# A change to a kernel

A Trainium2 kernel in raw Bass. Each change is traced through the code before it is run; then its result is given, and at the end why.

## The inputs

From the reference program:

~~~python
kernel_name = 'mk_macaron_d1_jaxref_r8_7f8258'
~~~

The reference program's inputs, by name, type and shape:

~~~text
L0_attn_x: float32 [8, 512, 128]
L0_attn_Wq: float32 [128, 1024]
L0_attn_Wk: float32 [128, 1024]
L0_attn_Wv: float32 [128, 1024]
L0_attn_Wo: float32 [1024, 128]
L0_ffn_gate_weight: float32 [32, 128]
L0_ffn_gate_bias: float32 [32]
L0_ffn_w_gate: float32 [32, 128, 64]
L0_ffn_w_up: float32 [32, 128, 64]
L0_ffn_w_down: float32 [32, 64, 128]
L0_ffn_shared_w_gate: float32 [128, 64]
L0_ffn_shared_w_up: float32 [128, 64]
L0_ffn_shared_w_down: float32 [64, 128]
L0_ffn_anchor_w_gate: float32 [16, 128, 32]
L0_ffn_anchor_w_up: float32 [16, 128, 32]
L0_ffn_anchor_w_down: float32 [16, 32, 128]
~~~

## The kernel

This version passes the check below. Parts that the changes do not touch are left out, as marked.

~~~python
from contextlib import ExitStack
import numpy as np
import concourse.bass as bass
from concourse import mybir
ALU = mybir.AluOpType
ACT = mybir.ActivationFunctionType
AX = mybir.AxisListType
F32 = mybir.dt.float32
F32R = mybir.dt.float32r
BF16 = mybir.dt.bfloat16
U32 = mybir.dt.uint32
P = 128
TB = 4
CH = TB * P
E, G, TOPK, MI = 32, 4, 6, 64
EG = E // G
L, AI = 16, 32
ROWS = E + L
NSPREAD = 4
SPREAD_TILES = (E * MI + L * AI) // P
HT = (E * MI + L * AI + MI + P - 1) // P
H, DK = 16, 64
LAG = 3
NEG = -1.0e30
EPS = 1e-5
HP = H // 2
KB_OFF = [0, 4 * P, 7 * P, 9 * P]
PW = TB * (TB + 1) // 2 * P
PT_BLOCKS = [(i, kb, q) for i in (0, 1) for kb in range(TB) for q in range(kb, TB)]
PT_GROUPS = [PT_BLOCKS[0:8], PT_BLOCKS[8:16], PT_BLOCKS[16:20]]
NPT = len(PT_GROUPS)
SMALL = 7 * P + E + TB * G * G
W_GROUPS = 3
GT = HT // W_GROUPS
def constants():
    ident = np.eye(P, dtype=np.float32)
    mask = np.where(np.arange(P)[None, :] > np.arange(P)[:, None], NEG, 0.0)
    halves = [np.tile(m[i * DK:(i + 1) * DK], (2, 1)) for m in (ident, mask) for i in (0, 1)]
    halves = halves[0:2] + [halves[2], halves[2], halves[3], halves[3]]
    iota = np.broadcast_to(np.arange(E, dtype=np.float32)[None, :], (P, E))
    tie = np.broadcast_to((np.arange(G)[None, :] < np.arange(G)[:, None]), (P, TB, G, G))
    small = np.concatenate([ident, *halves, iota, tie.reshape(P, -1)], 1)
    return small.astype(np.float32)
def build(nc, x_in, wg_in, wu_in, wd_in, gate_in, bias_in, wq_in, wk_in, wv_in, wo_in,
          small_in, cw_rows, out):
    T = x_in.shape[0]
    NT = T // P
    NC = T // CH
    HC = HT * P
    ctx = ExitStack()
    with ctx:
        def sb(name, shape, dt=F32):
            return ctx.enter_context(nc.sbuf_tensor(name, shape, dt))
        def sb_shared(name, shape, dt=F32):
            with nc.sbuf_tensor(name, shape, dt) as t:
                return t
        def sem(name):
            return ctx.enter_context(nc.semaphore(name))
# ... lines 59 to 77 left out
        NZ = 5
        z = [work[:, i * CH:(i + 1) * CH] for i in range(5, 5 + NZ)]
        spread = work[:, 10 * CH:].rearrange("p (k c) -> p k c", k=NSPREAD)
        prob = work[:, 0:4 * PW].rearrange("p (r i c) -> p r i c", r=2, i=2)
        values = [work[:, 10 * CH:].rearrange("p (t d) -> p t d", t=TB),
                  sb("values", [P, TB, CH])[:, :, :]]
        x = sb("x", [P, NT, P])
        bn = sb("bn", [P, TB, 6])
        mean_var = sb("mean_var", [P, TB, 2])
        mean = sb("mean", [P, NT])
        var_eps = sb("var_eps", [P, NT])
        std = sb("std", [P, NT])
        rstd0 = sb("rstd0", [P, NT])
        newton = sb("newton", [P, NT])
        pool_pace = sb("pool_pace", [P, 2 * TB])
        pace = sb("pace", [P, 1])
        rstd = sb("rstd", [P, NT])
        xn = sb("xn", [P, TB, P])
        xT_parts = [sb(f"xT_{n}", [P, 2 * CH], F32R) for n in ("hi", "lo")]
        score = sb("score", [P, TB, E])
        sc = sb("sc", [P, TB, E])
# ... lines 99 to 106 left out
        top = sb("top", [P, TB, 8])
        topi = sb("topi", [P, TB, 8], U32)
        topf = sb("topf", [P, TB, 8])
        onehot = sb("onehot", [P, TB, E, TOPK])
# ... lines 111 to 123 left out
        nmax = sb("nmax", [P, 2, 2, TB])
        rsum = sb("rsum", [P, 2, 2, TB])
        rrec = sb("rrec", [P, 2, 2, TB])
        pairs = [ctx.enter_context(nc.psum_tensor(f"banks{i}", [P, 2, 512], F32)) for i in range(4)]
        bank = [pairs[i // 2][:, i % 2, :] for i in range(8)]
        psG, psU, psY, psM = bank[0:3], bank[3:6], bank[6], bank[7]
        psS = pairs[0:2]
        psT, psA, psO = pairs[2], bank[6], bank[7]
        names = """consts_loaded attn_w_loaded
            stat_dve stat_act stat_rows stat_bn
            xn_ready xT_ps xT_sb logits_ps sigmoid_done route cwT_ps cwT_sb xT_hi xT_lo
            gate_up_ps cw_stored silu_done gated_done z_done z_hi z_lo down_ps
            y_evac yT_ps x_added
            aw_hi aw_lo
            a_xn a_xT_ps a_xT_hi a_xT_lo a_xres
            q_ps k_ps v_ps q_hi q_lo k_hi k_lo v_sb s_ps max_done exp_done rec_done norm_done
            pT_ps pT_act pT_dve ctx_ps ctx_sb out_ps outT_sb outT_ps out_added stored""".split()
        s = {n: sem("s_" + n) for n in names}
        x_loads = [sem(f"s_x_load{c}") for c in range(NC)]
# ... lines 143 to 147 left out
        def f32(ap):
            return ap.bitcast(F32)
        def mm3(pe, o, w, m, start, stop):
            pe.matmul(o, w[0], m[0], start=start, stop=False, skip_group_check=True)
            pe.matmul(o, w[0], m[1], start=False, stop=False, skip_group_check=True)
            return pe.matmul(o, w[1], m[0], start=False, stop=stop, skip_group_check=True)
        def of_chunk(ring, c, o=0, w=CH):
            if isinstance(c, int):
                return ring[:, (c % 2) * CH + o:(c % 2) * CH + o + w]
            return ring[:, bass.ds((c % 2) * CH + o, w)]
        def tiles(g, j):
            return g * HT + j + 1
        def two_ago(g, j):
            return g * HT + (j - 1 if j > 1 else -j)
        def spread_count(g, j):
            return 16 * (g * (SPREAD_TILES // NSPREAD) + j // NSPREAD + 1)
        def part_slot(j):
            return j % 4 if j < HT - 1 else 4
        def part_slot_free(g, j):
            return tiles(g, j) - (HT if j == HT - 1 else 4 if j > 3 else 5)
        ROUTE = 37
        def pair(b, p):
            return b * HP + p
        def ahead(b, p, d):
            return b + (p + d) // HP, (p + d) % HP
        def score_banks(p, u):
            return psS[(3 * p + u) % 2]
        def transposed(p, g, h=slice(0, 2)):
            n = len(PT_GROUPS[g])
            dst = pT[:, p % 2, 8 * g * P:(8 * g + n) * P].rearrange("p (k h c) -> p k h c", h=2, c=DK)
            src = psT[:, h, 0:n * DK].rearrange("p h (k c) -> p k h c", c=DK)
            return dst[:, :, h, :], src
        STD = [(0, 1, 1), (1, 2, 2), (2, NC, NC), (0, NC - 1, 2 * NC - 1), (NC - 1, NC, 2 * NC),
               (0, NC - 1, 3 * NC - 1), (NC - 1, NC, 3 * NC)]
        XT, LOGITS, YT, CWT = 2, 5, 8, 18
        SPLIT_LAST = 1, 2
        AW_SLOT = 11
        @block.sync
        def _(sp):
            def load_group(sp, k):
                cols = slice(k * GT * P, (k + 1) * GT * P)
                for w, src in enumerate((wg_in, wu_in)):
                    sp.dma_start(stage[:, k % 2, w, :], src[:, cols]).then_inc(w_loads[k], 16)
                sp.dma_start(wd[:, cols], wd_in[:, cols]).then_inc(w_loads[k], 16)
            def load_x(sp, c):
                sp.dma_start(x[:, c * TB:(c + 1) * TB, :],
                             x_in[c * CH:(c + 1) * CH, :].rearrange("(t p) d -> p t d", p=P)) \
                    .then_inc(x_loads[c], 16)
# ... lines 196 to 204 left out
            for k in range(2, W_GROUPS):
                sp.wait_ge(wsplit[k - 2], 2)
                load_group(sp, k)
            def spread_weights(g, first, store=None, after_attention=False):
                sp.wait_ge(s["cwT_sb"], g + 1)
                rows = cw_rows[bass.ds((g % 2) * ROWS, ROWS), :] if not isinstance(g, int) else \
                    cw_rows[(g % 2) * ROWS:(g % 2 + 1) * ROWS, :]
                sp.dma_start(rows, cwT[:, :]).then_inc(s["cw_stored"], 16)
# ... lines 213 to 215 left out
                for j in range(SPREAD_TILES):
                    if not (first and j < NSPREAD):
                        sp.wait_ge(s["z_done"], g * HT + j + 1 - NSPREAD - (1 if j < NSPREAD else 0))
                    n = P // (MI if j < E * MI // P else AI)
                    row = j * 2 if j < E * MI // P else E + (j - E * MI // P) * n
                    row = (g % 2) * ROWS + row
                    src = cw_rows[row:row + n, :] if isinstance(g, int) else \
                        cw_rows[bass.ds(row, n), :]
                    sp.dma_start(spread[:, j % NSPREAD, :],
# ... lines 225 to 228 left out
            def store_chunk(c):
                sp.wait_ge(s["x_added"], (c + NC) + 1)
                sp.dma_start(out[bass.ds(c * CH, CH), :].rearrange("(t p) d -> p t d", p=P),
                             x[:, bass.ds(c * TB, TB), :]).then_inc(s["stored"], 16)
            spread_weights(0, True)
            for k in range(W_GROUPS):
# ... lines 235 to 248 left out
        def _(pe):
            def to_columns(dst, src, n=TB):
                for t in range(n):
                    m = pe.transpose(dst[:, t * P:(t + 1) * P], src[:, t, :], ident)
                return m
            def prep_xT(g):
                pe.wait_ge(s["xn_ready"], g + 1)
                to_columns(psM, xn).then_inc(s["xT_ps"], 1)
            def logits(g, ps, xT):
                pe.wait_ge(s["xT_hi"], g + 1)
                for t in range(TB):
                    m = pe.matmul(ps[:, t * E:(t + 1) * E], xT[:, t * P:(t + 1) * P], gate_w[:, :],
                                  start=True, stop=True, skip_group_check=True)
                m.then_inc(s["logits_ps"], 1)
            def prep_logits(g):
                logits(g, psM, xT)
            def prep_cwT(g, ps=psM):
                pe.wait_ge(s["route"], (g + 1) * ROUTE)
                to_columns(ps, cw).then_inc(s["cwT_ps"], 1)
            def gate_up(g, j, first):
                if j == 0:
                    pe.wait_ge(s["xT_lo"], g + 1)
                if not (first and j < 3):
                    pe.wait_ge(s["gated_done"], tiles(g, j) - 3)
                c = slice(j * P, (j + 1) * P)
                xp = [of_chunk(t, g) for t in xT_parts]
                mm3(pe, psG[j % 3], [w[:, c] for w in wg], xp, True, True)
                mm3(pe, psU[j % 3], [w[:, c] for w in wu], xp, True, True) \
                    .then_inc(s["gate_up_ps"], 1)
            def down(g, j, first):
                pe.wait_ge(s["z_done"], tiles(g, j))
                if j == 0 and not first:
                    pe.wait_ge(s["y_evac"], g)
                if first and g == 0 and j % GT == 0:
                    pe.wait_ge(w_loads[j // GT], 48)
                pe.matmul(psY, wd[:, j * P:(j + 1) * P], z[part_slot(j)], start=j == 0,
                          stop=j == HT - 1, skip_group_check=True).then_inc(s["down_ps"], 1)
            def post_yT(g):
                pe.wait_ge(s["y_evac"], g + 1)
                to_columns(psM, yT[:, :].rearrange("p (t d) -> p t d", t=TB)).then_inc(s["yT_ps"], 1)
            def ffn_chunk(g, first, last, setup=False, before_attention=False):
                for j in range(HT):
                    if setup and j % GT == 0:
                        pe.wait_ge(wsplit[j // GT], 2)
                    if j == XT and not last:
                        if first and g == NC:
                            pe.wait_ge(s["out_added"], NC)
                        prep_xT(g + 1)
                    if j == 2 and first and g == NC:
                        pe.wait_ge(s["cwT_sb"], NC + 1)
                    if j == LOGITS and not last:
                        prep_logits(g + 1)
                    if j == YT and not first:
                        if not last:
                            pe.wait_ge(s["sigmoid_done"], g + 2)
                        post_yT(g - 1)
                    gate_up(g, j, first)
                    if before_attention and j == HT - 2:
                        pe.wait_ge(s["x_added"], NC - 1)
                        a_prep(0, psM)
                    if j >= LAG:
                        down(g, j - LAG, first)
                    elif not first:
                        down(g - 1, HT - LAG + j, False)
                    if j == CWT and not last:
                        if not first:
                            pe.wait_ge(s["x_added"], g)
                        prep_cwT(g + 1)
            def ffn(g0):
                if g0 == 0:
                    prep_xT(g0)
                    prep_logits(g0)
                    prep_cwT(g0)
                ffn_chunk(g0, True, False, setup=g0 == 0)
                with pe.Fori(g0 + 1, g0 + NC - 1) as g:
                    ffn_chunk(g, False, False)
                ffn_chunk(g0 + NC - 1, False, True, before_attention=g0 == 0)
                down(g0 + NC - 1, HT - 3, False)
                down(g0 + NC - 1, HT - 2, False)
                if g0 == 0:
                    pe.wait_ge(s["a_xT_lo"], 1)
                    pe.wait_ge(s["aw_lo"], 3)
                    pe.wait_ge(s["gated_done"], tiles(NC - 1, HT - 1))
                    project(0, 0, 1, psT[:, 0, :])
                    project(0, 0, 0, psT[:, 1, :])
                down(g0 + NC - 1, HT - 1, False)
                if g0 == 0:
                    scores(0, 0, 0, True)
                    scores(0, 0, 1, True)
                pe.wait_ge(s["x_added"], g0 + NC - 1)
                post_yT(g0 + NC - 1)
            def a_prep(b, ps):
                pe.wait_ge(s["a_xn"], b + 1)
                to_columns(ps, xn).then_inc(s["a_xT_ps"], 1)
            def project(b, p, which, ps):
                c = slice(p * P, (p + 1) * P)
                mm3(pe, ps, [w[:, which, c] for w in aw], [of_chunk(t, b) for t in xT_parts],
                    True, True).then_inc(s[("q_ps", "k_ps")[which]], 1)
            def project_values(parity, k, ps):
                t, i = k % TB, k // TB
                rows = slice(parity * CH + t * P, parity * CH + (t + 1) * P)
                mm3(pe, ps, [x[:, rows] for x in xT_parts],
                    [w[:, 2, i * CH:(i + 1) * CH] for w in aw], True, True).then_inc(s["v_ps"], 1)
            def scores(b, p, u, first, transposes_ready=None):
                n = pair(b, p)
                if u == 0:
# ... lines 355 to 377 left out
            def probT(b, p, g):
                for k, (i, kb, q) in enumerate(PT_GROUPS[g]):
                    o = q * (q + 1) // 2 * P + kb * P
                    for h in (0, 1):
                        r = slice(h * DK, (h + 1) * DK)
                        m = pe.transpose(psT[:, h, k * DK:(k + 1) * DK], prob[r, p % 2, i, o:o + P],
                                         ident[r, h * DK:(h + 1) * DK])
                m.then_inc(s["pT_ps"], 1)
            def attend(b, p):
                n = pair(b, p)
                pe.wait_ge(s["pT_dve"], 2 * n + 2)
                pe.wait_ge(s["pT_act"], 2 * n + 2)
                pe.wait_ge(s["v_sb"], b * HP + (TB if p < TB else HP))
                for kb in range(TB):
                    w = (TB - kb) * P
# ... lines 393 to 408 left out
            def rows_out(b):
                pe.wait_ge(s["outT_sb"], b + 1)
                to_columns(psO, outT[:, :].rearrange("p (t d) -> p t d", t=TB)).then_inc(s["outT_ps"], 1)
            def attn_slot(b, p, parity, first, last):
# ... lines 413 to 418 left out
                def second_ready():
                    if not (first and p == 0):
                        pe.wait_ge(s["norm_done"], 8 * n)
                        pe.wait_ge(s["pT_dve"], 2 * n - 1)
                def third_ready():
                    if not (first and p == 0):
                        pe.wait_ge(s["pT_dve"], 2 * n)
                        pe.wait_ge(s["pT_act"], 2 * n - 1)
# ... lines 427 to 494 left out
                if not (first and p == 0):
                    if have_q:
                        pe.wait_ge(s["q_lo"], n + 3)
                    else:
                        pe.wait_ge(s["ctx_sb"], n - 1)
                    attend(*ahead(b, p, -1))
                if p == 1 and not first:
                    rows_out(b - 1)
            def attention():
                pe.wait_ge(s["y_evac"], NC)
                project_values(0, 0, psA)
                pe.wait_ge(s["k_lo"], 1)
                project(0, 1, 1, psT[:, 0, :])
                scores(0, 0, 2, True)
                pe.wait_ge(s["q_lo"], 1)
                project(0, 1, 0, psT[:, 1, :])
                for k in (1, 2):
                    pe.wait_ge(s["v_sb"], k)
                    project_values(0, k, psA)
                for p in range(HP):
                    attn_slot(0, p, 0, True, False)
                for b in range(1, NC - 1):
                    for p in range(HP):
                        attn_slot(b, p, b % 2, False, False)
                for p in range(HP):
                    attn_slot(NC - 1, p, 1, False, True)
                pe.wait_ge(s["norm_done"], 8 * NC * HP)
                pe.wait_ge(s["pT_dve"], 2 * NC * HP - 1)
                probT(NC - 1, HP - 1, 1)
                project_out(NC - 1, HP - 2, False)
                pe.wait_ge(s["pT_dve"], 2 * NC * HP)
                pe.wait_ge(s["pT_act"], 2 * NC * HP - 1)
                probT(NC - 1, HP - 1, 2)
                attend(NC - 1, HP - 1)
                prep_cwT(NC, psT[:, 0, :])
                project_out(NC - 1, HP - 1, False)
                rows_out(NC - 1)
            ffn(0)
            attention()
            ffn(NC)
        @block.scalar
        def _(act):
            def row_std(n):
                c0, c1, measured = STD[n]
                act.wait_ge(s["stat_bn"], measured)
                c = slice(c0 * TB, c1 * TB)
                nc.scalar.activation(std[:, c], var_eps[:, c], ACT.Sqrt).then_inc(s["stat_act"], 1)
            def prep_copy(g, ps=psM):
                act.wait_ge(s["xT_ps"], g + 1)
                nc.scalar.activation(xT[:, :], ps, ACT.Copy).then_inc(s["xT_sb"], 1)
                nc.scalar.activation(of_chunk(xT_parts[0], g), ps, ACT.Copy) \
                    .then_inc(s["xT_hi"], 1)
            def prep_sigmoid(g, first=False, ps=psM):
                act.wait_ge(s["logits_ps"], g + 1)
                if not first:
                    act.wait_ge(s["route"], g * ROUTE)
                nc.scalar.activation(score[:, :, :].rearrange("p t e -> p (t e)"), ps[:, 0:TB * E],
                                     ACT.Sigmoid).then_inc(s["sigmoid_done"], 1)
            def prep_cwT(g, ps=psM):
                act.wait_ge(s["cwT_ps"], g + 1)
                if not (isinstance(g, int) and g == 0):
                    act.wait_ge(s["cw_stored"], 16 * g)
                nc.scalar.activation(cwT[:, :], ps[0:ROWS, :], ACT.Copy).then_inc(s["cwT_sb"], 1)
            def y_copy(g):
                act.wait_ge(s["down_ps"], tiles(g, HT - 1))
                nc.scalar.activation(yT[:, :], psY, ACT.Copy).then_inc(s["y_evac"], 1)
            def split_hi(k, ws=range(2)):
                act.wait_ge(w_loads[k], 48)
                c = slice(k * GT * P, (k + 1) * GT * P)
                for w in ws:
                    dst = (wg, wu)[w]
                    nc.scalar.activation(dst[0][:, c], stage[:, k % 2, w, :], ACT.Copy) \
                        .then_inc(wsplit_hi[k], 1)
            def ffn_chunk(g, first, last, std_n=None):
                for j in range(HT):
                    if std_n == 2 and j in SPLIT_LAST:
                        split_hi(2, (SPLIT_LAST.index(j),))
                    if j == XT + 2 and not last:
                        prep_copy(g + 1)
                    if j == CWT + 1 and not last:
                        prep_cwT(g + 1)
                    if j == LOGITS + 1 and not last:
                        prep_sigmoid(g + 1)
                    if std_n == 3 and j == 12:
                        row_std(3)
                    if std_n == 3 and j >= AW_SLOT and j - AW_SLOT < 3:
                        attn_split_hi(j - AW_SLOT)
                    if std_n == 3 and j == HT - 1:
                        a_xT_high(0, psM)
                    act.wait_ge(s["gate_up_ps"], tiles(g, j))
                    if not (first and j < 2):
                        act.wait_ge(s["gated_done"], two_ago(g, j))
                    nc.scalar.activation(silu[j % 2], psG[j % 3], ACT.Silu) \
                        .then_inc(s["silu_done"], 1)
                    if j == 2 and not first:
                        y_copy(g - 1)
                if first:
                    row_std(std_n)
            def ffn(g0):
                ffn_chunk(g0, True, False, 2 if g0 == 0 else 6)
                with act.Fori(g0 + 1, g0 + NC - 1) as g:
                    ffn_chunk(g, False, False)
                ffn_chunk(g0 + NC - 1, False, True, 3 if g0 == 0 else None)
                if g0 == 0:
                    part_hi(0, 0, 1, True)
                    part_hi(0, 0, 0, True)
                y_copy(g0 + NC - 1)
            def attn_split_hi(w):
                if w == 0:
                    act.wait_ge(s["attn_w_loaded"], 64)
                nc.scalar.activation(aw[0][:, w, :], attn_w[:, w, :], ACT.Copy).then_inc(s["aw_hi"], 1)
            def a_xT_high(b, ps):
                act.wait_ge(s["a_xT_ps"], b + 1)
                nc.scalar.activation(of_chunk(xT_parts[0], b), ps, ACT.Copy) \
                    .then_inc(s["a_xT_hi"], 1)
            def part_hi(b, p, which, early, special=False):
                n = pair(b, p)
                act.wait_ge(s[("q_ps", "k_ps")[which]], n + 1)
                if not early:
                    act.wait_ge(s["s_ps"], 3 * n - 3)
                nc.scalar.activation(qk[which][0][:, p % 2, :], psT[:, 1 - which, :] if early else psT[:, 1, :] if special else psA,
                                     ACT.Copy, scale=(float(DK) ** -0.5, 1.0)[which]) \
                    .then_inc(s[("q_hi", "k_hi")[which]], 1)
            def value_copy(b, k, first, ps):
                act.wait_ge(s["v_ps"], b * HP + k + 1)
                if k % TB == 0 and not first:
                    act.wait_ge(s["ctx_ps"], b * HP + k - TB)
                nc.scalar.activation(values[k // TB][:, k % TB, :], ps, ACT.Copy) \
                    .then_inc(s["v_sb"], 1)
            def exp(b, p, u, early):
                n = pair(b, p)
                act.wait_ge(s["max_done"], 3 * n + u + 1)
                if u == 0 and not early:
                    act.wait_ge(s["pT_ps"], NPT * n - NPT)
                ps = score_banks(p, u)
                for i in (0, 1):
                    for qb, so in (((3, 0),), ((2, 0),), ((1, 0), (0, 2 * P)))[u]:
                        o = qb * (qb + 1) // 2 * P
                        w = (qb + 1) * P
                        m = nc.scalar.activation(prob[:, p % 2, i, o:o + w], ps[:, i, so:so + w], ACT.Exp,
                                                 bias=nmax[:, p % 2, i, qb:qb + 1],
                                                 accum_out=rsum[:, p % 2, i, qb:qb + 1])
                m.then_inc(s["exp_done"], 1)
            def pT_copy(b, p, g, early):
                n = pair(b, p)
                act.wait_ge(s["pT_ps"], n * NPT + g + 1)
                if not early:
                    act.wait_ge(s["ctx_ps"], n - 1)
                dst, src = transposed(p, g, slice(2 - g, 2))
                nc.scalar.activation(dst, src, ACT.Copy).then_inc(s["pT_act"], 1)
            def outT_copy(b):
                act.wait_ge(s["out_ps"], b * HP + HP)
                nc.scalar.activation(outT[:, :], psO, ACT.Copy).then_inc(s["outT_sb"], 1)
            def ctx_copy(b, p, early):
                n = pair(b, p)
                act.wait_ge(s["ctx_ps"], n + 1)
                if not early:
                    act.wait_ge(s["out_ps"], n)
                nc.scalar.activation(ctx_sum[:, :], psA, ACT.Copy).then_inc(s["ctx_sb"], 1)
            def attn_slot(b, p, first, last):
# ... lines 655 to 663 left out
                if p == 4 and not last:
                    a_xT_high(b + 1, psA)
                elif p == 4:
                    prep_copy(NC, psA)
                elif p == 5 and last:
                    prep_sigmoid(NC, ps=psA)
                if have_q and not special:
# ... lines 671 to 675 left out
                if have_q and special:
                    part_hi(*ahead(b, p, 2), 1, False, True)
                if p == 1 and not first:
                    outT_copy(b - 1)
                if have_q:
                    part_hi(*ahead(b, p, 2), 0, False)
                if have_s:
                    exp(*ahead(b, p, 1), 1, False)
                    exp(*ahead(b, p, 1), 2, False)
                if p == 1 and first:
                    row_std(4)
                if p == 3 and last:
                    row_std(5)
            def attention():
                exp(0, 0, 0, True)
                exp(0, 0, 1, True)
                value_copy(0, 0, True, psA)
                part_hi(0, 1, 1, True)
                exp(0, 0, 2, True)
                part_hi(0, 1, 0, True)
                value_copy(0, 1, True, psA)
                value_copy(0, 2, True, psA)
                for p in range(HP):
                    attn_slot(0, p, True, False)
                for b in range(1, NC - 1):
                    for p in range(HP):
                        attn_slot(b, p, False, False)
                for p in range(HP):
                    attn_slot(NC - 1, p, False, True)
                ctx_copy(NC - 1, HP - 2, False)
                pT_copy(NC - 1, HP - 1, 1, False)
                pT_copy(NC - 1, HP - 1, 2, False)
                ctx_copy(NC - 1, HP - 1, False)
                prep_cwT(NC, psT[:, 0, :])
                outT_copy(NC - 1)
            row_std(0)
            prep_copy(0)
            prep_sigmoid(0, True)
            split_hi(0)
            split_hi(1)
            prep_cwT(0)
            row_std(1)
            ffn(0)
            attention()
            ffn(NC)
        @block.vector
        def _(dve):
            def finish_std(n):
                k = n * 5
                c = slice(STD[n][0] * TB, STD[n][1] * TB)
                dve.wait_ge(s["stat_act"], n + 1)
                nc.vector.reciprocal(rstd0[:, c], std[:, c]).then_inc(s["stat_dve"], 1)
                dve.wait_ge(s["stat_dve"], k + 1)
                nc.vector.tensor_tensor(newton[:, c], rstd0[:, c], rstd0[:, c], ALU.mult) \
                    .then_inc(s["stat_dve"], 1)
                dve.wait_ge(s["stat_dve"], k + 2)
                nc.vector.tensor_tensor(newton[:, c], newton[:, c], var_eps[:, c], ALU.mult) \
                    .then_inc(s["stat_dve"], 1)
                dve.wait_ge(s["stat_dve"], k + 3)
                nc.vector.tensor_scalar(newton[:, c], newton[:, c], -0.5, 1.5, ALU.mult, ALU.add) \
                    .then_inc(s["stat_dve"], 1)
                dve.wait_ge(s["stat_dve"], k + 4)
                nc.vector.tensor_tensor(rstd[:, c], rstd0[:, c], newton[:, c], ALU.mult) \
                    .then_inc(s["stat_dve"], 1)
                dve.wait_ge(s["stat_dve"], k + 5)
            def chunk_stats(c, k):
                rows_stats(c)
                rows_mean(c, k)
            def rows_stats(c):
                nc.vector.tensor_copy(pace[:, :], ident[:, 0:1])
                for t in range(TB):
                    m = nc.vector.bn_stats(bn[:, t, :], x[:, bass.ds(c * TB + t, 1), :]
                                           .rearrange("p a d -> p (a d)"))
                m.then_inc(s["stat_rows"], 1)
            def rows_mean(c, k):
                dve.wait_ge(s["stat_rows"], k * 2 + 1)
                nc.vector.tensor_copy(pace[:, :], ident[:, 0:1])
                for t in range(TB):
                    m = nc.vector.bn_aggr(mean_var[:, t, :], bn[:, t, :])
                m.then_inc(s["stat_rows"], 1)
                dve.wait_ge(s["stat_rows"], k * 2 + 2)
                nc.vector.tensor_copy(mean[:, bass.ds(c * TB, TB)], mean_var[:, :, 0])
                nc.vector.tensor_scalar(var_eps[:, bass.ds(c * TB, TB)], mean_var[:, :, 1],
                                        EPS, None, ALU.add).then_inc(s["stat_bn"], 1)
            def normalise(c, done, ts=range(TB)):
                for t in ts:
                    m = nc.vector.tensor_scalar(
                        xn[:, t, :], x[:, bass.ds(c * TB + t, 1), :].rearrange("p a d -> p (a d)"),
                        mean[:, bass.ds(c * TB + t, 1)], rstd[:, bass.ds(c * TB + t, 1)],
                        ALU.subtract, ALU.mult)
                if t == TB - 1:
                    m.then_inc(s[done], 1)
            def step(ins):
                ins.then_inc(s["route"], 1)
            tt = nc.vector.tensor_tensor
            def route_scores(g):
                dve.wait_ge(s["sigmoid_done"], g + 1)
                step(tt(sc[:, :, :], score[:, :, :], bias[:, :].unsqueeze(1).broadcast_to([P, TB, E]),
                        ALU.add))
                dve.wait_ge(s["route"], g * ROUTE + 1)
                v = sc[:, :, :].rearrange("p t (a b) -> p (t a) b", a=G)
                step(tt(t4[0][:, :, :], v[:, :, 0:4], v[:, :, 4:8], ALU.max))
                step(tt(t4[1][:, :, :], v[:, :, 0:4], v[:, :, 4:8], ALU.min))
            def route_top2(g):
                hi, lo = t4
                dve.wait_ge(s["route"], g * ROUTE + 3)
                step(tt(t2[0][:, :, :], hi[:, :, 0:2], hi[:, :, 2:4], ALU.max))
                step(tt(t2[1][:, :, :], hi[:, :, 0:2], hi[:, :, 2:4], ALU.min))
                step(tt(t2[2][:, :, :], lo[:, :, 0:2], lo[:, :, 2:4], ALU.max))
                dve.wait_ge(s["route"], g * ROUTE + 6)
                step(tt(t2[3][:, :, :], t2[1][:, :, :], t2[2][:, :, :], ALU.max))
# ... lines 787 to 818 left out
            def route_topk(g):
                dve.wait_ge(s["route"], g * ROUTE + 19)
                nc.vector.tensor_copy(pace[:, :], ident[:, 0:1])
                for t in range(TB):
                    step(nc.vector.max(top[:, t, :], masked[:, t, :]))
            def route_places(g):
                dve.wait_ge(s["route"], g * ROUTE + 23)
                nc.vector.tensor_copy(pace[:, :], ident[:, 0:1])
                for t in range(TB):
                    step(nc.vector.max_index(topi[:, t, :], top[:, t, :], masked[:, t, :]))
                dve.wait_ge(s["route"], g * ROUTE + 27)
                step(nc.vector.tensor_copy(topf[:, :, :], topi[:, :, :]))
            def route_onehot(g):
                dve.wait_ge(s["route"], g * ROUTE + 28)
                step(tt(onehot[:, :, :, :], iota.unsqueeze(1).unsqueeze(3).broadcast_to([P, TB, E, TOPK]),
                        topf[:, :, 0:TOPK].unsqueeze(2).broadcast_to([P, TB, E, TOPK]),
                        ALU.is_equal))
            def route_chosen(g):
                dve.wait_ge(s["route"], g * ROUTE + 29)
                step(nc.vector.tensor_reduce(chosen[:, :, :], onehot[:, :, :, :], AX.X, ALU.add))
                step(tt(anch[:, :, :], onehot[:, :, 0:E:2, 0], onehot[:, :, 1:E:2, 0], ALU.add))
# ... lines 840 to 849 left out
            def route_scale(g):
                dve.wait_ge(s["route"], g * ROUTE + 35)
                step(nc.vector.reciprocal(wrec[:, :, :], wsum_e[:, :, :]))
                dve.wait_ge(s["route"], g * ROUTE + 36)
                step(nc.vector.scalar_tensor_tensor(
                    out=cw[:, :, 0:E], in0=wts[:, :, :], scalar=0.1,
                    in1=wrec[:, :, :].broadcast_to([P, TB, E]), op0=ALU.mult, op1=ALU.mult))
            def route_halves(g):
                route_scores(g)
                route_top2(g)
            ROUTING = {7: route_halves, 8: route_group_score, 10: route_group_rank,
                       11: route_mask, 12: route_topk, 13: route_places, 14: route_onehot,
                       15: route_chosen, 16: route_weights, 17: route_scale}
            def xT_low(g):
                dve.wait_ge(s["xT_hi"], g + 1)
                tt(of_chunk(xT_parts[1], g), xT[:, :], f32(of_chunk(xT_parts[0], g)), ALU.subtract) \
                    .then_inc(s["xT_lo"], 1)
            def add_y(g, g0):
                xs = x[:, bass.ds((g - g0) * TB, TB), :]
                dve.wait_ge(s["yT_ps"], g + 1)
                tt(xs, xs, psM.rearrange("p (t d) -> p t d", t=TB), ALU.add) \
                    .then_inc(s["x_added"], 1)
            def ffn_chunk(g, g0, first, last):
                measure = g0 == 0 and not first
                at_stats, at_mean = (10, 11) if last else (19, 20)
                before_attention = g0 == 0 and last
                for j in range(HT):
                    if j == 0 and not last:
                        dve.wait_ge(s["xT_ps"], g + 1)
                        normalise(g + 1 - g0, "xn_ready")
                    dve.wait_ge(s["silu_done"], tiles(g, j))
                    tt(gated[j % 3], psU[j % 3], silu[j % 2], ALU.mult) \
                        .then_inc(s["gated_done"], 1)
                    if j == 9 and not first:
                        add_y(g - 1, g0)
                    if j == XT + 3 and not last:
                        xT_low(g + 1)
                    if j in ROUTING and not last:
                        ROUTING[j](g + 1)
                    if j == at_stats and measure:
                        dve.wait_ge(s["x_added"], g)
                        rows_stats(g - 1)
                    if j == at_mean and measure:
                        rows_mean(g - 1, g - 1 + NC)
                    if first and g0 == 0 and j in FIRST_STATS:
                        c = FIRST_STATS[j]
                        dve.wait_ge(x_loads[c], 16)
                        chunk_stats(c, c)
                    if before_attention and j == 15:
                        finish_std(3)
                    if before_attention and j == 16:
                        a_rows(0, True, range(TB))
                    if before_attention and j == 17:
                        a_residual(0)
                    dve.wait_ge(s["gated_done"], tiles(g, j))
                    if not (first and (j < 4 or j == HT - 1)):
                        dve.wait_ge(s["down_ps"], part_slot_free(g, j))
                    if j < SPREAD_TILES:
                        dve.wait_ge(spread_loads[j % NSPREAD], spread_count(g, j))
                        tt(z[part_slot(j)], gated[j % 3], spread[:, j % NSPREAD, :], ALU.mult) \
                            .then_inc(s["z_done"], 1)
                    else:
                        nc.vector.tensor_scalar(z[part_slot(j)], gated[j % 3], 0.5, None, ALU.mult) \
                            .then_inc(s["z_done"], 1)
                if before_attention:
                    a_xT_low(0, psM)
                    part_lo(0, 0, 1, True)
                    part_lo(0, 0, 0, True)
                if first:
                    finish_std(2 if g0 == 0 else 6)
            def ffn(g0):
                ffn_chunk(g0, g0, True, False)
                with dve.Fori(g0 + 1, g0 + NC - 1) as g:
                    ffn_chunk(g, g0, False, False)
                ffn_chunk(g0 + NC - 1, g0, False, True)
            FIRST_STATS = dict(zip((2, 3, 4, 6, 9, 19), range(2, NC)))
            def a_rows(b, first, ts):
                if not first and ts[0] == 0:
                    dve.wait_ge(s["a_xT_ps"], b)
                normalise(b, "a_xn", ts)
            def a_residual(b):
                dve.wait_ge(s["a_xn"], b + 1)
                xs = x[:, bass.ds(b * TB, TB), :]
                tt(xs, xs, xn[:, :, :], ALU.add).then_inc(s["a_xres"], 1)
            def a_xT_low(b, ps):
                dve.wait_ge(s["a_xT_hi"], b + 1)
                tt(of_chunk(xT_parts[1], b), ps, f32(of_chunk(xT_parts[0], b)), ALU.subtract) \
                    .then_inc(s["a_xT_lo"], 1)
            def part_lo(b, p, which, early, special=False):
                n = pair(b, p)
                dve.wait_ge(s[("q_hi", "k_hi")[which]], n + 1)
                hi, lo = [t[:, p % 2, :] for t in qk[which]]
                ps = psT[:, 1 - which, :] if early else psT[:, 1, :] if special else psA
                if which == 0:
                    nc.vector.scalar_tensor_tensor(out=lo, in0=ps, scalar=float(DK) ** -0.5, in1=f32(hi),
                                                   op0=ALU.mult, op1=ALU.subtract) \
                        .then_inc(s["q_lo"], 1)
                else:
                    tt(lo, ps, f32(hi), ALU.subtract).then_inc(s["k_lo"], 1)
            def row_max(b, p, u):
# ... lines 950 to 956 left out
            def row_rec(b, p):
                n = pair(b, p)
                dve.wait_ge(s["exp_done"], 3 * n + 3)
                nc.vector.reciprocal(rrec[:, p % 2, :, :], rsum[:, p % 2, :, :]).then_inc(s["rec_done"], 1)
            def pT_copy(b, p, g, early):
                n = pair(b, p)
                dve.wait_ge(s["pT_ps"], n * NPT + g + 1)
                if not early:
                    dve.wait_ge(s["ctx_ps"], n - 1)
                nc.vector.tensor_copy(*transposed(p, g, slice(0, 2 - g))).then_inc(s["pT_dve"], 1)
            def add_out(b):
                dve.wait_ge(s["outT_ps"], b + 1)
                dve.wait_ge(s["a_xres"], b + 1)
                xs = x[:, bass.ds(b * TB, TB), :]
                tt(xs, xs, psO.rearrange("p (t d) -> p t d", t=TB), ALU.add) \
                    .then_inc(s["out_added"], 1)
            def attn_slot(b, p, first, last):
# ... lines 974 to 997 left out
                    row_max(*ahead(b, p, 1), 2)
                pT_copy(b, p, 0, first and p < 2)
                if p in (1, 2) and not last:
                    a_rows(b + 1, False, (2 * (p - 1), 2 * (p - 1) + 1))
                if p == 3 and not last:
                    a_residual(b + 1)
                if p == 0 and first:
                    dve.wait_ge(s["x_added"], NC)
                    chunk_stats(NC - 1, 2 * NC - 1)
                if p == 2 and first:
                    finish_std(4)
                if p == 3 and last:
                    finish_std(5)
                    normalise(0, "xn_ready")
                if last and p >= 6:
                    for k in list(ROUTING)[3 * (p - 6):3 * (p - 5)]:
                        ROUTING[k](NC)
            def attention():
                row_max(0, 0, 0)
                row_max(0, 0, 1)
                add_y(NC - 1, 0)
                part_lo(0, 1, 1, True)
                row_max(0, 0, 2)
                part_lo(0, 1, 0, True)
                for p in range(HP):
                    attn_slot(0, p, True, False)
                for b in range(1, NC - 1):
                    for p in range(HP):
                        attn_slot(b, p, False, False)
                for p in range(HP):
                    attn_slot(NC - 1, p, False, True)
                pT_copy(NC - 1, HP - 1, 1, False)
                for k in list(ROUTING)[6:]:
                    ROUTING[k](NC)
                add_out(NC - 1)
                dve.wait_ge(s["out_added"], NC)
                chunk_stats(NC - 1, 3 * NC - 1)
            dve.wait_ge(s["consts_loaded"], 48)
            dve.wait_ge(x_loads[0], 16)
            chunk_stats(0, 0)
            finish_std(0)
            normalise(0, "xn_ready")
            nc.vector.tensor_copy(half[:, :], small[:, P:7 * P])
            nc.vector.memset(cw[:, :, ROWS:], 0.0)
            xT_low(0)
            for k in ROUTING:
                ROUTING[k](0)
            dve.wait_ge(x_loads[1], 16)
            chunk_stats(1, 1)
            finish_std(1)
            ffn(0)
            attention()
            ffn(NC)
            add_y(2 * NC - 1, NC)
        @block.gpsimd
        def _(pool):
            def split_lo(k, w):
                c = slice(k * GT * P, (k + 1) * GT * P)
                dst = (wg, wu)[w]
                pool.wait_ge(wsplit_hi[k], w + 1)
                nc.gpsimd.tensor_tensor(dst[1][:, c], stage[:, k % 2, w, :], f32(dst[0][:, c]),
                                        ALU.subtract).then_inc(wsplit[k], 1)
            for w in range(2):
                split_lo(0, w)
            for w in range(2):
                split_lo(1, w)
            for w in range(2):
                split_lo(2, w)
            pool.wait_ge(s["consts_loaded"], 48)
            for w in range(3):
                pool.wait_ge(s["aw_hi"], w + 1)
                nc.gpsimd.tensor_tensor(aw[1][:, w, :], attn_w[:, w, :], f32(aw[0][:, w, :]),
                                        ALU.subtract).then_inc(s["aw_lo"], 1)
            def norm(n, par):
                pool.wait_ge(s["rec_done"], 2 * n + par + 1)
                nc.gpsimd.tensor_tensor(pool_pace[:, par:par + 1], ident[:, 0:1], ident[:, 0:1], ALU.add)
                for i in (0, 1):
                    for qb in (3, 2, 1, 0):
                        o = qb * (qb + 1) // 2 * P
                        t = prob[:, par, i, o:o + (qb + 1) * P]
                        nc.gpsimd.tensor_scalar(t, t, rrec[:, par, i, qb:qb + 1], 1.0, ALU.mult, ALU.mult) \
                            .then_inc(s["norm_done"], 1)
            for n in range(NC * HP // 2):
                norm(n, 0)
                norm(n, 1)
def kernel(L0_attn_x, L0_attn_Wq, L0_attn_Wk, L0_attn_Wv, L0_attn_Wo, L0_ffn_gate_weight,
# ... lines 1084 to 1089 left out
    B, S, D = x.shape
    def interleave(w):
        w = np.asarray(w)
        n = P // w.shape[2]
        return w.reshape(-1, n, D, w.shape[2]).transpose(0, 3, 1, 2)
    def hidden_columns(experts, anchors, shared):
        parts = [interleave(w).transpose(3, 0, 1, 2).reshape(D, -1) for w in (experts, anchors)]
        parts.append(np.asarray(shared))
        w = np.zeros((D, HT * P), np.float32)
        w[:, :sum(p.shape[1] for p in parts)] = np.concatenate(parts, 1)
        return w
# ... lines 1101 to 1120 left out
    args = [nc.dram_tensor("in_" + n, a.shape, mybir.dt.from_np(a.dtype), kind="ExternalInput").ap()
            for n, a in arrays.items()]
    out = nc.dram_tensor("out_rows", (B * S, D), F32, kind="ExternalOutput").ap()
    cw_rows = nc.dram_tensor("cw_rows", (2 * ROWS, CH), F32).ap()
# ... lines 1125 to 1128 left out
~~~

## The check

Each version is built for the chip and then run in the instruction-level simulator with its race detector on. The run must end, and the outputs must be finite and agree with the reference within bounds. A version can fail by a data race, a semaphore race, a deadlock, NaN or inf, wrong values, a read of memory that it has not written, or a refusal by the build. The simulator fills memory that was never written with NaN and refuses most reads of bytes that still belong to an earlier tile.

## Change 1, to the kernel above

~~~diff
--- before.py
+++ after.py
@@ -23,6 +23,8 @@
 LAG = 3
 NEG = -1.0e30
 EPS = 1e-5
+NEWTON = 3
+RSTD_OPS = 2 + 4 * NEWTON
 HP = H // 2
 KB_OFF = [0, 4 * P, 7 * P, 9 * P]
 PW = TB * (TB + 1) // 2 * P
@@ -86,7 +88,6 @@
         mean_var = sb("mean_var", [P, TB, 2])
         mean = sb("mean", [P, NT])
         var_eps = sb("var_eps", [P, NT])
-        std = sb("std", [P, NT])
         rstd0 = sb("rstd0", [P, NT])
         newton = sb("newton", [P, NT])
         pool_pace = sb("pool_pace", [P, 2 * TB])
@@ -130,7 +131,7 @@
         psS = pairs[0:2]
         psT, psA, psO = pairs[2], bank[6], bank[7]
         names = """consts_loaded attn_w_loaded
-            stat_dve stat_act stat_rows stat_bn
+            stat_dve stat_rows stat_bn
             xn_ready xT_ps xT_sb logits_ps sigmoid_done route cwT_ps cwT_sb xT_hi xT_lo
             gate_up_ps cw_stored silu_done gated_done z_done z_hi z_lo down_ps
             y_evac yT_ps x_added
@@ -177,8 +178,6 @@
             dst = pT[:, p % 2, 8 * g * P:(8 * g + n) * P].rearrange("p (k h c) -> p k h c", h=2, c=DK)
             src = psT[:, h, 0:n * DK].rearrange("p h (k c) -> p k h c", c=DK)
             return dst[:, :, h, :], src
-        STD = [(0, 1, 1), (1, 2, 2), (2, NC, NC), (0, NC - 1, 2 * NC - 1), (NC - 1, NC, 2 * NC),
-               (0, NC - 1, 3 * NC - 1), (NC - 1, NC, 3 * NC)]
         XT, LOGITS, YT, CWT = 2, 5, 8, 18
         SPLIT_LAST = 1, 2
         AW_SLOT = 11
@@ -534,11 +533,6 @@
             ffn(NC)
         @block.scalar
         def _(act):
-            def row_std(n):
-                c0, c1, measured = STD[n]
-                act.wait_ge(s["stat_bn"], measured)
-                c = slice(c0 * TB, c1 * TB)
-                nc.scalar.activation(std[:, c], var_eps[:, c], ACT.Sqrt).then_inc(s["stat_act"], 1)
             def prep_copy(g, ps=psM):
                 act.wait_ge(s["xT_ps"], g + 1)
                 nc.scalar.activation(xT[:, :], ps, ACT.Copy).then_inc(s["xT_sb"], 1)
@@ -565,9 +559,9 @@
                     dst = (wg, wu)[w]
                     nc.scalar.activation(dst[0][:, c], stage[:, k % 2, w, :], ACT.Copy) \
                         .then_inc(wsplit_hi[k], 1)
-            def ffn_chunk(g, first, last, std_n=None):
+            def ffn_chunk(g, first, last, setup=False, before_attention=False):
                 for j in range(HT):
-                    if std_n == 2 and j in SPLIT_LAST:
+                    if setup and j in SPLIT_LAST:
                         split_hi(2, (SPLIT_LAST.index(j),))
                     if j == XT + 2 and not last:
                         prep_copy(g + 1)
@@ -575,11 +569,9 @@
                         prep_cwT(g + 1)
                     if j == LOGITS + 1 and not last:
                         prep_sigmoid(g + 1)
-                    if std_n == 3 and j == 12:
-                        row_std(3)
-                    if std_n == 3 and j >= AW_SLOT and j - AW_SLOT < 3:
+                    if before_attention and j >= AW_SLOT and j - AW_SLOT < 3:
                         attn_split_hi(j - AW_SLOT)
-                    if std_n == 3 and j == HT - 1:
+                    if before_attention and j == HT - 1:
                         a_xT_high(0, psM)
                     act.wait_ge(s["gate_up_ps"], tiles(g, j))
                     if not (first and j < 2):
@@ -588,13 +580,11 @@
                         .then_inc(s["silu_done"], 1)
                     if j == 2 and not first:
                         y_copy(g - 1)
-                if first:
-                    row_std(std_n)
             def ffn(g0):
-                ffn_chunk(g0, True, False, 2 if g0 == 0 else 6)
+                ffn_chunk(g0, True, False, setup=g0 == 0)
                 with act.Fori(g0 + 1, g0 + NC - 1) as g:
                     ffn_chunk(g, False, False)
-                ffn_chunk(g0 + NC - 1, False, True, 3 if g0 == 0 else None)
+                ffn_chunk(g0 + NC - 1, False, True, before_attention=g0 == 0)
                 if g0 == 0:
                     part_hi(0, 0, 1, True)
                     part_hi(0, 0, 0, True)
@@ -682,10 +672,6 @@
                 if have_s:
                     exp(*ahead(b, p, 1), 1, False)
                     exp(*ahead(b, p, 1), 2, False)
-                if p == 1 and first:
-                    row_std(4)
-                if p == 3 and last:
-                    row_std(5)
             def attention():
                 exp(0, 0, 0, True)
                 exp(0, 0, 1, True)
@@ -708,39 +694,44 @@
                 ctx_copy(NC - 1, HP - 1, False)
                 prep_cwT(NC, psT[:, 0, :])
                 outT_copy(NC - 1)
-            row_std(0)
             prep_copy(0)
             prep_sigmoid(0, True)
             split_hi(0)
             split_hi(1)
             prep_cwT(0)
-            row_std(1)
             ffn(0)
             attention()
             ffn(NC)
         @block.vector
         def _(dve):
-            def finish_std(n):
-                k = n * 5
-                c = slice(STD[n][0] * TB, STD[n][1] * TB)
-                dve.wait_ge(s["stat_act"], n + 1)
-                nc.vector.reciprocal(rstd0[:, c], std[:, c]).then_inc(s["stat_dve"], 1)
-                dve.wait_ge(s["stat_dve"], k + 1)
-                nc.vector.tensor_tensor(newton[:, c], rstd0[:, c], rstd0[:, c], ALU.mult) \
-                    .then_inc(s["stat_dve"], 1)
-                dve.wait_ge(s["stat_dve"], k + 2)
-                nc.vector.tensor_tensor(newton[:, c], newton[:, c], var_eps[:, c], ALU.mult) \
-                    .then_inc(s["stat_dve"], 1)
-                dve.wait_ge(s["stat_dve"], k + 3)
-                nc.vector.tensor_scalar(newton[:, c], newton[:, c], -0.5, 1.5, ALU.mult, ALU.add) \
-                    .then_inc(s["stat_dve"], 1)
-                dve.wait_ge(s["stat_dve"], k + 4)
-                nc.vector.tensor_tensor(rstd[:, c], rstd0[:, c], newton[:, c], ALU.mult) \
-                    .then_inc(s["stat_dve"], 1)
-                dve.wait_ge(s["stat_dve"], k + 5)
+            def rows_rstd(c, k):
+                cols = bass.ds(c * TB, TB)
+                r0, nw, v = rstd0[:, cols], newton[:, cols], var_eps[:, cols]
+                dve.wait_ge(s["stat_bn"], k + 1)
+                n = k * RSTD_OPS
+                def done(i):
+                    dve.wait_ge(s["stat_dve"], n + i)
+                def op(ins):
+                    ins.then_inc(s["stat_dve"], 1)
+                op(nc.vector.tensor_scalar(newton[:, cols].bitcast(U32), v.bitcast(U32), 1, None,
+                                           ALU.logical_shift_right))
+                done(1)
+                op(nc.vector.tensor_scalar(r0.bitcast(U32), nw.bitcast(U32), -1.0, float(0x5f3759df),
+                                           ALU.mult, ALU.add))
+                for i in range(NEWTON):
+                    done(2 + 4 * i)
+                    op(nc.vector.tensor_tensor(nw, r0, r0, ALU.mult))
+                    done(3 + 4 * i)
+                    op(nc.vector.tensor_tensor(nw, nw, v, ALU.mult))
+                    done(4 + 4 * i)
+                    op(nc.vector.tensor_scalar(nw, nw, -0.5, 1.5, ALU.mult, ALU.add))
+                    done(5 + 4 * i)
+                    op(nc.vector.tensor_tensor(rstd[:, cols] if i == NEWTON - 1 else r0, r0, nw, ALU.mult))
+                done(RSTD_OPS)
             def chunk_stats(c, k):
                 rows_stats(c)
                 rows_mean(c, k)
+                rows_rstd(c, k)
             def rows_stats(c):
                 nc.vector.tensor_copy(pace[:, :], ident[:, 0:1])
                 for t in range(TB):
@@ -891,12 +882,11 @@
                         rows_stats(g - 1)
                     if j == at_mean and measure:
                         rows_mean(g - 1, g - 1 + NC)
+                        rows_rstd(g - 1, g - 1 + NC)
                     if first and g0 == 0 and j in FIRST_STATS:
                         c = FIRST_STATS[j]
                         dve.wait_ge(x_loads[c], 16)
                         chunk_stats(c, c)
-                    if before_attention and j == 15:
-                        finish_std(3)
                     if before_attention and j == 16:
                         a_rows(0, True, range(TB))
                     if before_attention and j == 17:
@@ -915,8 +905,6 @@
                     a_xT_low(0, psM)
                     part_lo(0, 0, 1, True)
                     part_lo(0, 0, 0, True)
-                if first:
-                    finish_std(2 if g0 == 0 else 6)
             def ffn(g0):
                 ffn_chunk(g0, g0, True, False)
                 with dve.Fori(g0 + 1, g0 + NC - 1) as g:
@@ -1004,10 +992,9 @@
                 if p == 0 and first:
                     dve.wait_ge(s["x_added"], NC)
                     chunk_stats(NC - 1, 2 * NC - 1)
-                if p == 2 and first:
-                    finish_std(4)
+                if p == 3 and not first:
+                    rows_rstd(b - 1, b - 1 + 2 * NC)
                 if p == 3 and last:
-                    finish_std(5)
                     normalise(0, "xn_ready")
                 if last and p >= 6:
                     for k in list(ROUTING)[3 * (p - 6):3 * (p - 5)]:
@@ -1035,7 +1022,6 @@
             dve.wait_ge(s["consts_loaded"], 48)
             dve.wait_ge(x_loads[0], 16)
             chunk_stats(0, 0)
-            finish_std(0)
             normalise(0, "xn_ready")
             nc.vector.tensor_copy(half[:, :], small[:, P:7 * P])
             nc.vector.memset(cw[:, :, ROWS:], 0.0)
@@ -1044,7 +1030,6 @@
                 ROUTING[k](0)
             dve.wait_ge(x_loads[1], 16)
             chunk_stats(1, 1)
-            finish_std(1)
             ffn(0)
             attention()
             ffn(NC)
~~~

### Trace

**Step 1. The hunks, in order.**
- Constants: `NEWTON = 3`, `RSTD_OPS = 2 + 4 * NEWTON` = 14.
- Buffer `std` [P, NT] goes; later SBUF allocations move down by NT·4 bytes.
- Semaphore `stat_act` goes; table `STD` goes.
- ACT: `row_std` and its seven calls go (n = 0 to 6); the `std_n` flags become `setup` and `before_attention`.
- DVE: `finish_std` and its seven calls go. `rows_rstd(c, k)` arrives, over `rstd0`, `newton`, `var_eps`, `rstd`, `stat_bn` and `stat_dve`.
- `rows_rstd` is called from `chunk_stats`, after `rows_mean` in `ffn_chunk`, and at attention `p == 3 and not first`.

**Step 2. The flags on ACT.** Old `std_n == 2` was true for g0 == 0, first chunk; `setup=g0 == 0` gives the same. Old `std_n == 3` was true for the last chunk with g0 == 0; `before_attention=g0 == 0` matches. `split_hi(2, ...)`, `attn_split_hi` and `a_xT_high(0, psM)` therefore stay at the same j. The loop call passes neither flag, and previously passed None. No printed line still names `std`, `STD` or `stat_act`.

**Step 3. Count of `stat_dve` inside one call.** The shift is increment 1 and the magic subtraction is 2. For i = 0: `done(2)`, op 3, `done(3)`, op 4, `done(4)`, op 5, `done(5)`, op 6. For i = 1: `done(6)` to `done(9)`, ending at 10. For i = 2: `done(10)` to `done(13)`, ending at 14, then `done(RSTD_OPS)` = 14. Each dependent read follows a wait for its producer. The Trainium skill's Vector page says DRAIN does not make a same-engine read-after-write safe; these waits supply what it requires.

**Step 4. Are the k values consecutive across calls?** The base `n = k * RSTD_OPS` needs calls in order k = 0, 1, 2 and so on.
- Prologue: `chunk_stats(0, 0)`, `chunk_stats(1, 1)`.
- First FFN chunk: `FIRST_STATS` visits c = 2 to NC−1 with k = c. Its six entries imply NC = 8 if the list is fully used: k = 2 to 7.
- FFN loop g = 1 to NC−2: k = NC to 2NC−3; last chunk g = NC−1: k = 2NC−2.
- Attention b = 0, p = 0: k = 2NC−1.
- Attention b = 1 to NC−1, p = 3: k = b−1+2NC, that is 2NC to 3NC−2.
- After attention: `chunk_stats(NC - 1, 3 * NC - 1)`.

There are no gaps or repeats, and `ffn(NC)` has `measure` false and `g0 == 0` false, so it makes no calls. With NC = 8 the total is 24·14 = 336, below the counts `route` already reaches (16·37 = 592).

**Step 5. Can the attention call hang?** At p = 3 it waits for `stat_bn` ≥ b+2NC, so `rows_mean(b - 1, ...)` must have been issued earlier on the same DVE stream. That call lies in the omitted lines of `attn_slot`. The last round gives evidence: the old `finish_std(5)` stood at this spot, and its ACT partner waited for `stat_bn` = 3NC−1, including chunk NC−2. Had `rows_mean(NC-2)` stood later, the passing version would have hung. The same function body serves the earlier rounds; whether their placement is identical is not printed. Nothing printed points the other way.

**Step 6. Does each normalise see the right pass of rstd?**
- Chunk 0, pass one: `chunk_stats(0, 0)` ends in `done(14)`, then `normalise(0)`. Chunk 1 is ready before `ffn(0)`; chunk 2 (k = 2, j = 2) is ready before g = 1, j = 0.
- Pass two overwrites rstd[g−1] at j = 20 of chunk g (HT = 21), while `normalise` at that chunk's j = 0 used g+1. The old value of g−1 was read two chunks earlier, or in the prologue for g = 1, in order on DVE.
- `a_rows(0)` at j = 16 of the last chunk needs k = NC, computed at g = 1. `a_rows(NC-1)` runs at b = NC−2 and needs k = 2NC−1, finished at b = 0.
- Pass three of b−1 is written at p = 3 of round b, after `a_rows(b-1)` in round b−2. `normalise(0, "xn_ready")` in the last round reads chunk 0 from b = 1. Chunk NC−1 is finished before `ffn(NC)`.

`mean` is written just before the `var_eps` instruction that carries the `stat_bn` increment. DVE is strict FIFO, and `rows_rstd` waits for that increment before its chain.

**Step 7. Ordering lost with `stat_act` and the ACT waits on `stat_bn`.** Candidates are overwrites formerly covered by those waits.
- `a_rows(0)` writes `xn` after PE's `prep_xT(NC-1)`: DVE has already passed `xT_low(NC-1)`, whose `xT_hi` followed ACT's wait on `xT_ps`. Closed.
- ACT's `prep_copy(1)` overwrites `xT`: it waits for `xT_ps` ≥ 2, which follows `xn_ready` from a DVE normalise issued after `xT_low(0)`. Closed.
- `prep_copy(NC, psA)` waits for `xT_ps`, behind `normalise(0)` at p = 3, a later DVE point than the removed wait. Closed.
- `var_eps` loses its ACT reader, so rewriting it has only DVE accesses to order.

The FFN loop and middle attention rounds contained none of the removed calls, so their own handshakes stand without them.

**Step 8. Is the arithmetic right?** The shift runs on uint32 views with immediate 1; the scalar-operand page says raw-bit mode makes logical shifts exact on the 32-bit lane and takes an immediate as raw bits, so the builder must encode integer 1 as 1. The argument is an int where others are floats.

The next instruction is fp32 arithmetic on uint32: for variance 1, bits 0x3f800000 shift to 0x1fc00000 = 532676608. Then 1597463007 − 532676608 ≈ 1064786399. Rounding near 2^30 is about 64 to 128 units in the last place, relative error near 1e-5, beside a seed error of about 3.4 percent. The result is positive and fits uint32.

Newton steps bring the error to about 1.7e-3, 4.5e-6, then below fp32 resolution. The 2^24 limit on exact integers costs nothing here.

**Step 9. Operand legality and initial bytes.** `v` is written by `rows_mean`, `nw` by the shift, `r0` by the subtraction, each before its first read. All are SBUF, 4-byte, starting at partition 0, so no quadrant mismatch arises. Dynamic `bass.ds` slices with a bitcast already occur in `f32(of_chunk(...))` inside the loop, and symbolic waits occur as `g * ROUTE + 19`. Other allocations are declared in omitted lines; their placement after the 128-byte shift is not judged.

**Step 10. Weighing.** No fault was found. The riskiest new access is the repeated read and rewrite of `newton` and `rstd0` on one engine, closed by the `done(i)` wait before each dependent instruction. Residual risks are the encoding of the shift immediate and the unseen position of `rows_mean` in attention. The forecast is that the version will pass.

Verdict before the run: it passes the check (chance of passing: 88 in 100).

### Result

The version failed with a data race.

~~~text
PsumBankConflict: PSUM bank conflict (core 0): PE WRITE(banks3) and the earlier Activation READ(banks3) both use PSUM bank 7, partitions 0-31, and nothing orders them: the earlier instruction is Activation instruction #8 and engine PE is only synchronized with Activation instructions through #5.
Prior Instruction I-9464 : ACT Activation wait:S[s_cwT_ps]>=1 out=[dt.float32@cwT_set:[[512, 48], [1, 512]]] in=[dt.float32@banks3_set+512:[[1024, 48], [1, 512]], 0, 1, 0] func=ActivationFunctionType.Copy  update:S[s_cwT_sb]++1
Current Instruction I-652 :  PE Matmult wait:S[s_xn_ready]>=2 out=[dt.float32@banks3_set+512:[[1024, 128], [1, 128]]] in=[dt.float32@small_set:[[992, 128], [1, 128]], dt.float32@xn_set:[[512, 128], [1, 128]]] start_tensor_calc=True stop_tensor_calc=True is_transpose=True tile_size=(128, 128) tile_position=(0, 0) 
~~~

## Trying a fix

PE's transpose I-652, behind `xn_ready` >= 2, is `prep_xT(1)` writing `psM`, bank 7. ACT's read I-9464 is `prep_cwT(0)` copying `psM` to `cwT`. It is ACT instruction #8: two from `prep_copy(0)`, one sigmoid, four splits, then this copy. PE is ordered only through #5, the last of `split_hi(0)`, by way of `wsplit[0]`. Before the change, ACT ran `row_std(1)` after `prep_cwT(0)`, and DVE's `finish_std(1)` waited for its `stat_act` before issuing `normalise(1)`; `xn_ready` thus carried the copy's completion to PE. Removing that pair opened the race. PE must wait for `cwT_sb` >= 1 before `prep_xT(1)`. A wait there guards the overwrite itself. In later chunks the `cwT` copy precedes an ACT `silu_done` that DVE awaits before `normalise`, so only setup needs it.

~~~diff
--- before.py
+++ after.py
@@ -293,4 +293,6 @@
                         if first and g == NC:
                             pe.wait_ge(s["out_added"], NC)
+                        if setup:
+                            pe.wait_ge(s["cwT_sb"], 1)
                         prep_xT(g + 1)
                     if j == 2 and first and g == NC:
~~~

The copy that reads bank 7 raises `cwT_sb` to 1, so PE starts `prep_xT(1)` only after it. The copy needs only PE's earlier `prep_cwT(0)`, hence no cycle. The second `cwT_sb` increment needs `cwT_ps` 2, issued after this wait, so the count is safe. Remaining risks are orderings that other removed `stat_act` or `stat_bn` waits gave through left-out lines, the place of `rows_mean` in attention, and the uint32 seed arithmetic. A pass is likely. Chance of passing: 77 in 100.

The patched version passed the check.

The run confirms that waiting for `cwT_sb` orders the reported pair and that no other checked fault remains; the patched version was not run on a chip. The patch cures the fault. It keeps the change whole. The forecast's "needs only" is false: the copy also queues behind `split_hi(1)`, which waits for `w_loads[1]`. Before the change `prep_xT(1)` already waited behind the same ACT instructions, through `stat_act` and `xn_ready`, so the new wait adds no cycle. The forecast's sentence on later chunks does not hold for chunk NC, whose DVE `normalise` comes before any silu of that chunk is awaited. Its copy reads `psT[:, 0, :]`, not `psM`, and PE is ordered after it by the `outT_sb` wait in `rows_out(NC - 1)`, since `outT_copy(NC - 1)` follows the copy on ACT.

## Why change 1 failed

The rule is the Trainium skill's, on its PSUM page: accesses by two engines to one bank and quadrant must be ordered. Before the change a statistics round trip protected these lines by accident, since it named neither `psM` nor `cwT`. A chip could be harmed: the page gives wrong reads and `PSUM_COLLISION` for overlap, and PE finishing first would overwrite the routing weights before they are copied.

The trace in hindsight. Step 7 went wrong. It set out to list "overwrites formerly covered by those waits" but tested only `xn`, `xT`, `psA` and `var_eps`. It never tested `psM`, which ACT reads in `prep_cwT(0)` immediately before the removed `row_std(1)`. Its clearance of the FFN loop stands, but the race is in the first FFN chunk.

The printed code showed it. In the printed lines, DVE's remaining ACT waits before `normalise(1, "xn_ready")` are `xT_hi` and `sigmoid_done`, met by the second and third ACT instructions. PE's `gate_up` skips its `gated_done` wait for `first and j < 3`. In the chunks that are not first in an FFN pass, the `gated_done` wait at j = 1 covers the copy, through the silu issued after it.

Step 10 consequently ranked the `newton` chain as riskiest. Step 6's j = 20 holds for the loop only, and the last chunk uses 11. Its "round b−2" does not hold for b = 1, where `a_rows(0)` runs in the last FFN chunk, still earlier on DVE.

To carry over. When a change removes a cross-engine round trip, list the earlier instructions whose completion it carried to another engine. For each buffer or PSUM bank that they read or write, find which remaining wait orders the other engine's next conflicting access after them. In PSUM, any two accesses by different engines to one bank and quadrant conflict.
